# A change to a kernel

A Trainium2 kernel in raw Bass. Each change is traced through the code before it is run; then its result is given, and at the end why.

## The inputs

From the reference program:

~~~python
kernel_name = 'mk_vit_tower_cls_d2_tok_img256_r4_68784e'
~~~

The reference program's inputs, by name, type and shape:

~~~text
x: float32 [128, 1, 96, 96]
cls_tok: float32 [1, 1, 64]
L0_tok_W: float32 [7, 64]
L0_tok_b: float32 [64]
L0_attn_base_phases: float32 [2048, 64]
L0_attn_Wk1: float32 [64, 64]
L0_attn_bk1: float32 [64]
L0_attn_Wk2: float32 [64, 32]
L0_attn_bk2: float32 [32]
L0_attn_Wq1: float32 [64, 64]
L0_attn_bq1: float32 [64]
L0_attn_Wq2: float32 [64, 32]
L0_attn_bq2: float32 [32]
L0_attn_Wvc: float32 [64, 64]
L0_attn_bvc: float32 [64]
L0_attn_Wvp: float32 [64, 64]
L0_attn_bvp: float32 [64]
L0_attn_Wg1: float32 [64, 16]
L0_attn_bg1: float32 [16]
L0_attn_Wg2: float32 [16, 2]
L0_attn_bg2: float32 [2]
L0_attn_ln_g: float32 [64]
L0_attn_ln_b: float32 [64]
L0_attn_Wo: float32 [64, 64]
L0_attn_bo: float32 [64]
L0_ffn_Wg: float32 [8, 64]
L0_ffn_bg: float32 [8]
L0_ffn_W1: float32 [8, 256, 64]
L0_ffn_b1: float32 [8, 256]
L0_ffn_W2: float32 [8, 64, 256]
L0_ffn_b2: float32 [8, 64]
L1_attn_nu_log: float32 [64]
L1_attn_theta_log: float32 [64]
L1_attn_gamma_log: float32 [64]
L1_attn_B_re: float32 [64, 64]
L1_attn_B_im: float32 [64, 64]
L1_attn_C_re: float32 [64, 64]
L1_attn_C_im: float32 [64, 64]
L1_ffn_ln1_w: float32 [64]
L1_ffn_ln2_w: float32 [64]
L1_ffn_wq: float32 [64, 64]
L1_ffn_wk: float32 [32, 64]
L1_ffn_wv: float32 [32, 64]
L1_ffn_wo: float32 [64, 64]
L1_ffn_router_w: float32 [8, 64]
L1_ffn_w1: float32 [8, 170, 64]
L1_ffn_w2: float32 [8, 64, 170]
L1_ffn_w3: float32 [8, 170, 64]
~~~

## The kernel

This version passes the check below. Parts that the changes do not touch are left out, as marked.

~~~python
import numpy as np
import concourse.bass as bass
from concourse import mybir
from contextlib import ExitStack
F32 = mybir.dt.float32
F32R = mybir.dt.float32r
ALU = mybir.AluOpType
ACT = mybir.ActivationFunctionType
AX = mybir.AxisListType
B = 128
D = 64
L = 65
T = 5
NT = L // T
TOK = T * B
HALF = TOK // 2
E = 8
# ... lines 18 to 25 left out
def need(eng, sem, value):
    if not isinstance(value, int) or value > 0:
        eng.wait_ge(sem, value)
# ... lines 29 to 32 left out
        self.nc, self.ctx, self.phase, self.mine = nc, ctx, phase, []
        ctx.callback(self.hand_back)
    def sb(self, name, shape, dt=F32):
        return self.ctx.enter_context(self.nc.sbuf_tensor(f"{self.phase}_{name}", shape, dt))
    def ps(self, name, rows, cols):
        banks = -(-cols // 512)
        return self.ctx.enter_context(self.nc.psum_tensor(f"{self.phase}_{name}", [rows, banks * 512], F32))
    def sems(self, names):
        new = [self.nc.alloc_semaphore(f"{self.phase}_{n}") for n in names.split()]
        self.mine += new
        return new
# ... lines 44 to 48 left out
        self.eng, self.sem, self.total, self.k, self.i, self.per = eng, sem, 0, 0, 0, 0
    def enter(self, i, per):
        self.i, self.per, self.k = i, per, 0
    def leave(self, steps):
        assert self.k == self.per, (self.k, self.per)
        self.total, self.i, self.k, self.per = self.total + steps * self.per, 0, 0, 0
    def leave_straight(self):
        assert not self.per
        self.total, self.k = self.total + self.k, 0
    def link(self, ins):
        ins.then_inc(self.sem, 1)
        self.k += 1
        self.eng.wait_ge(self.sem, self.i * self.per + (self.total + self.k))
# ... lines 62 to 64 left out
        mine = self.i * self.per + (self.total + self.k)
        yield
        self.eng.wait_ge(self.sem, mine)
def norm_statistics(dve, chain, src, cen, sq, stats, rstd_asked, eps=EPS_LN):
    mean, var = stats[:, 0, :], stats[:, 1, :]
    chain.link(dve.tensor_reduce(mean, src, axis=AX.X, op=ALU.add))
# ... lines 71 to 73 left out
    chain.link(dve.tensor_reduce(var, sq, axis=AX.X, op=ALU.add))
# ... lines 75 to 90 left out
EARLY = dict(rowsT=32, ident=B, tokW=512, tokb=512, cls=D, wkq1=128, wkq2=128, bkq2=1, wg1=16, wg2=32, bg2=2, bo0=D, wvc=D,
             wvp=128, phase=L, wo0=128, lng=1, lnb=1, stack2=D, quarter=1, half_pi=1,
             feat_sign=1, sin_scale=1, sin_bias=1, causal0=L, pos_norm=L, descend=T * E)
MIDDLE = dict(up0=CH0 * SPLIT, down0=2 * E * D, gate0=E, gbias0=E, b1=CH0, b2=E // 2)
LATE = dict(up1=2 * CH1 * SPLIT, down1=2 * E * D, gate1=E, ln1=1, ln2=1,
            bN=D, gam=1, nu=1, theta=1, cT=D, c_sign=1, rotJ=128,
            wqx=128, wkx=128, fold=128, ropeq=L, ropek=L, wv=32, wvh=128, wo1=D, mask1=L)
def columns(widths):
    out, at = {}, 0
    for name, w in widths.items():
        out[name] = slice(at, at + w)
        at += w
    return out, at
def tokenizer(nc, x, dram_early, dram_middle, dram_late, early, middle, late, h, minus_half, nT, late_in):
# ... lines 105 to 108 left out
    ec, _ = columns(EARLY)
    with ExitStack() as ctx:
        def sb(name, shape, dt=F32):
            return ctx.enter_context(nc.sbuf_tensor(name, shape, dt))
        def sem(name):
            return ctx.enter_context(nc.semaphore(name))
        images = [sb(f"images{n}", [IMG, GROUP, IMG]) for n in range(GROUPS)]
        filtered = [sb(f"filtered{k}", [128, QUADS, IMG]) for k in range(2)]
        Y = sb("rows_done", [IMG, NR, B])
        Z = sb("maps", [128, GRID * B])
        psF = [ctx.enter_context(nc.psum_tensor(f"ps_rows{k}", [128, 512], F32)) for k in range(2)]
        psT = [ctx.enter_context(nc.psum_tensor(f"ps_turned{k}", [IMG, QUADS, 128], F32)) for k in range(2)]
# ... lines 121 to 124 left out
        rows_mm, rows_out, turned, turned_out = (sem(n) for n in ("rows_mm", "rows_out", "turned", "turned_out"))
# ... lines 126 to 131 left out
            def _(sp):
                sp.dma_start(early[:, first], dram_early[:, first]).then_inc(rows_in, 16)
                for n in range(GROUPS):
                    sp.dma_start(images[n][:, :, :], x[:, n * GROUP:(n + 1) * GROUP, :]).then_inc(x_in[n], 16)
                sp.dma_start(early[:, rest], dram_early[:, rest]).then_inc(early_in, 16)
            @block.gpsimd
            def _(pool):
                pool.memset(minus_half[:, :], -0.5).then_inc(half_set, 1)
                pool.wait_ge(half_set, 1)
                pool.memset(nT[D:, :], 1.0).then_inc(ones, 1)
                pool.wait_ge(early_in, 16)
                pool.dma_start(middle[:, :], dram_middle).then_inc(late_in, 16)
                pool.dma_start(late[:, :], dram_late).then_inc(late_in, 16)
# ... lines 145 to 154 left out
                def turn(n):
                    pe.wait_ge(rows_out, n + 1)
                    need(pe, turned_out, n - 1)
                    for b in range(QUADS):
                        last = pe.transpose(psT[n % 2][:, b, :], filtered[n % 2][:, b, :], early[:, ec["ident"]])
                    last.then_inc(turned, 1)
# ... lines 161 to 182 left out
            def _(act):
                for n in range(GROUPS):
                    act.wait_ge(rows_mm, n + 1)
                    need(act, turned, n - 1)
                    act.copy(filtered[n % 2][:, :, :].rearrange("p b c -> p (b c)"),
                             psF[n % 2][:, 0:QUADS * IMG]).then_inc(rows_out, 1)
                for half in range(2):
                    act.wait_ge(cols_mm, half + 1)
                    act.copy(Z[:, half * 512:(half + 1) * 512], psZ[:, half * 512:(half + 1) * 512]).then_inc(cols_out, 1)
            @block.vector
            def _(dve):
                for n in range(GROUPS):
                    dve.wait_ge(turned, n + 1)
                    into = Y[:, :, n * GROUP:(n + 1) * GROUP].rearrange("c r (q b) -> c r q b", q=QUADS)
                    dve.tensor_copy(into, psT[n % 2][:, :, :].rearrange("c b (q r) -> c r q b", r=NR)).then_inc(turned_out, 1)
                dve.wait_ge(early_in, 16)
                dve.tensor_copy(h[:, 0, :], early[:, ec["cls"]]).then_inc(cls_out, 1)
                for i in range(GRID):
                    dve.wait_ge(tok_mm, i + 1)
                    dve.tensor_tensor(h[:, 1 + GRID * i:1 + GRID * (i + 1), :].rearrange("p j d -> p (j d)"),
                                      psH[i % 2][:, :], early[:, ec["tokb"]], ALU.add).then_inc(tok_out, 1)
def tiles(t, g):
    return t[:, bass.ds(g * TOK, TOK)]
def pieces():
    return [(0, 512), (512, TOK - 512)]
def attention0(nc, early, h, n_all, minus_half, nT, late_in):
    c, _ = columns(EARLY)
    with ExitStack() as ctx:
        sb = Room(nc, ctx, "attention0").sb
# ... lines 212 to 219 left out
def project0(nc, early, c, h, minus_half, nT, phi, gate_diff):
    NG = 16
    with ExitStack() as ctx:
        room = Room(nc, ctx, "project0")
        sb, ps = room.sb, room.ps
# ... lines 225 to 230 left out
        psT, psA, psB, psG = ps("psT", D, TOK), ps("psA", 128, TOK), ps("psB", 128, TOK), ps("psG", B, T * NG)
# ... lines 232 to 240 left out
            def _(pool):
                def add_norm(g):
                    pool.wait_ge(n_set, g + 1)
                    pool.tensor_tensor(moved[:, :, :], n_tile[g % 2][:, :, :],
                                       early[:, c["bo0"]].unsqueeze(1).to_broadcast([B, T, D]), ALU.add).then_inc(moved_set, 1)
                    pool.wait_ge(moved_set, g + 1)
                    tile = h[:, g * T:(g + 1) * T, :]
                    pool.tensor_tensor(tile, tile, moved[:, :, :], ALU.add).then_inc(added, 1)
                    pool.wait_ge(added, g + 1)
                pool.memset(first[:, 0:1], 0.0).then_inc(first_set, 1)
                for g in range(NT):
                    rstd_step(pool, stats[g % 3], minus_half, rstd_asked, rstd, g + 1)
                    if g >= 2:
                        add_norm(g - 2)
                add_norm(NT - 2)
                add_norm(NT - 1)
# ... lines 257 to 350 left out
                        last = pe.transpose(psT[:, t * B:(t + 1) * B], n_tile[g % 2][:, t, :], early[:, c["ident"]])
# ... lines 352 to 387 left out
    for part in two_pi:
# ... lines 389 to 394 left out
        room = Room(nc, ctx, "content0")
        sb, ps = room.sb, room.ps
# ... lines 397 to 407 left out
        def batches(t, i, rows=slice(0, 64)):
# ... lines 409 to 411 left out
            def _(pool):
                pool.memset(kf[64:, :, :], 0.0).then_inc(c_blank, 1)
                pool.memset(qf[64:, :, :], 0.0).then_inc(c_blank, 1)
                pool.memset(val[64:, :, :], 0.0).then_inc(c_blank, 1)
                pool.memset(score[64:, :, :], 0.0).then_inc(c_blank, 1)
# ... lines 417 to 509 left out
def combine0(nc, early, c, h, nT, content, gates, cs, cs_diag, late_in):
    W = 8
    TILES = [(0, 1)] + [(1 + W * k, W) for k in range((L - 1) // W)]
    N = len(TILES)
    with ExitStack() as ctx:
        room = Room(nc, ctx, "combine0")
        sb, ps = room.sb, room.ps
# ... lines 517 to 521 left out
        halves = sb("halves", [B, W])
        psP = ps("psP", 128, W * B)
        psC, psQ, psW = ([ps(f"{name}{k}", B, W * D) for k in range(n)] for name, n in (("psC", 1), ("psQ", 2), ("psW", 1)))
        psN = ps("psN", 128, W // 2 * B)
        psC, psQ, psW = ([x[:, :].rearrange("b (t d) -> b t d", d=D) for x in y] for y in (psC, psQ, psW))
# ... lines 527 to 530 left out
        ident = early[:, c["ident"]]
        def over(x, n):
            return x[:, 0:n].unsqueeze(2).to_broadcast([B, n, D])
        with nc.Block() as block:
            @block.gpsimd
            def _(pool):
                pool.memset(halves[:, :], -0.5).then_inc(half_set, 1)
                pool.wait_ge(half_set, 1)
                for g, (t0, n) in enumerate(TILES):
                    pool.wait_ge(rstd_asked, g + 1)
                    pool.tensor_tensor(stats[g % 2][:, 2, 0:n], stats[g % 2][:, 1, 0:n], halves[:, 0:n], ALU.pow).then_inc(rstd, 1)
                pool.wait_ge(late_in, 32)
            @block.vector
            def _(dve):
                chain = Chain(dve, step)
                def sums(g):
# ... lines 547 to 550 left out
                    for k in range(n):
# ... lines 552 to 554 left out
                        else:
                            ins = dve.scalar_tensor_tensor(z[g % 2][:, k, :], values, turn, before, ALU.mult, ALU.add)
# ... lines 557 to 640 left out
            def _(pe):
# ... lines 642 to 663 left out
                def turn(g):
                    n = TILES[g][1]
                    pe.wait_ge(normed_set, g + 1)
                    need(pe, NT_set, g)
                    if n == 1:
                        last = pe.transpose(psN[0:D, 0:B], normed[g % 2][:, 0, :], ident)
                    else:
                        for k in range(n // 2):
                            last = pe.transpose(psN[:, k * B:(k + 1) * B],
                                                normed[g % 2][:, 2 * k:2 * k + 2, :].rearrange("b t d -> b (t d)"), ident)
                    last.then_inc(N_mm, 1)
# ... lines 675 to 703 left out
    for at, (values, place, top) in enumerate(((val, first, m1), (left, second, m2))):
        over = lambda x: x.unsqueeze(2).to_broadcast([B, T, E])
        yield from chain.spread(dve.tensor_reduce(top, values, axis=AX.X, op=ALU.max))
        yield from chain.spread(dve.tensor_tensor(eq, values, over(top), ALU.is_equal))
        yield from chain.spread(dve.tensor_tensor(ranked, eq, descend, ALU.mult))
        yield from chain.spread(dve.tensor_reduce(best, ranked, axis=AX.X, op=ALU.max))
# ... lines 710 to 713 left out
def over_bodies(eng, body, chain=None, per=0):
# ... lines 715 to 719 left out
    if chain is not None:
        chain.leave(1)
    for g in range(1, NT - 1):
# ... lines 723 to 729 stand in the diff
    PAIRS = E // 2
    KINDS = 1 + layer
    chunks = CHUNKS0 if layer == 0 else CHUNKS1
    units = [(p, half, chunk) for p in range(PAIRS) for half in range(2) for chunk in chunks[p]]
# ... lines 734 to 736 left out
    col_of, piece_ends, at = {}, [], 0
    for p in range(PAIRS):
        for kind in range(KINDS):
# ... lines 740 to 765 left out
    with ExitStack() as ctx:
        room = Room(nc, ctx, f"moe{layer}")
        sb, ps = room.sb, room.ps
        w_hi, w_lo = sb("w_hi", [128, NUP], F32R), sb("w_lo", [128, NUP], F32R)
        w_gate = sb("w_gate", [128, 2 * E], F32R)
        nTr = [sb(f"nT_parts{k}", [128, TOK], F32R) for k in range(2)]
        nrm, split = sb("nrm", [B, T, D]), sb("split", [B, T, 128])
        cen, sq, stats = sb("cen", [B, T, D]), sb("sq", [B, T, D]), sb("stats", [B, 3, T])
        hid = [sb(f"hid{k}", [128, HALF]) for k in range(NHID)]
# ... lines 775 to 780 stand in the diff
        tiny = {k: sb("r_" + k, [B, T]) for k in "m0 m1 m2 best diff ex den rec w2 sum".split()}
        psU = [ps(f"psU{k}", 128, HALF) for k in range(4 if layer == 0 else 5)]
        psY = ps("psY", 128, 1024)[:, :].rearrange("p (x n) -> p x n", x=2)[:, :, 0:HALF]
# ... lines 784 to 798 stand in the diff
            else:
                need(eng, hid_act, g * ACT_PER + (act_upto[u] - (ACT_PER if u < 0 else 0)))
        def wait_ring(eng, g, u):
# ... lines 802 to 821 stand in the diff
            @block.gpsimd
            def _(pool):
# ... lines 824 to 856 stand in the diff
                scale = late[:, c["ln2"]] if layer == 1 else 1.0
                begin = 0
                for end in piece_ends:
                    cols = slice(up_cols.start + begin, up_cols.start + end)
                    act.activation(w_hi[:, begin:end], late[:, cols], ACT.Copy, scale=scale).then_inc(w_hi_set, 1)
                    begin = end
                act.activation(w_gate[:, 0:E], late[:, gate_cols], ACT.Copy, scale=scale).then_inc(w_hi_set, 1)
                def high_parts(g):
                    act.wait_ge(n_set, g + 1)
                    need(act, T_mm, g * len(TURNS))
                    act.copy(split[:, :, 0:D].bitcast(F32R), nrm[:, :, :]).then_inc(hi_set, 1)
                def keep_transposed(g, slot, part):
                    t0, t1 = TURNS[part]
# ... lines 870 to 875 stand in the diff
                        act.activation(tiny["ex"][:, :], tiny["diff"][:, :], ACT.Exp).then_inc(exp_set, 1)
                    else:
                        act.activation(small["prob"][:, :, :], small["d"][:, :, :], ACT.Tanh, scale=0.5).then_inc(exp_set, 1)
# ... lines 879 to 885 stand in the diff
                    else:
                        ins = act.copy(dst, psY)
                    ins.then_inc(y_out, 1)
                def evict(g, u):
                    if layer == 1:
                        act.wait_ge(up_mm, g * UPG + (u + 1))
                        bank = gate_bank[u]
                        before = [v for v in range(u) if gate_bank[v] == bank]
                        wait_evicted(act, g, before[-1] if before else max(v for v in range(UPG) if gate_bank[v] == bank) - UPG)
# ... lines 895 to 900 left out
                                       bias=late[:, c["b1"]][:, k:k + 1]).then_inc(hid_act, 1)
# ... lines 902 to 907 stand in the diff
                            if p > 0:
                                read_y(g, slot, p - 1)
                            elif before:
                                read_y(g - 1, 1 - slot, PAIRS - 1)
# ... lines 912 to 926 left out
            def _(dve):
                chain = Chain(dve, step)
                def norm(g):
# ... lines 930 to 938 left out
                    dve.tensor_scalar(var, var, 1.0 / D, EPS_LN if layer == 0 else EPS_RMS, ALU.mult, ALU.add).then_inc(rstd_asked, 1)
# ... lines 940 to 969 left out
                def end_routing(g):
                    dst = weights[:, bass.ds(g * T, T), :]
                    if layer == 0:
# ... lines 973 to 978 left out
                        dve.tensor_tensor(dst, S["first"], S["second"], ALU.add).then_inc(routed, 1)
                    else:
# ... lines 981 to 996 left out
                        yield from chain.spread(dve.tensor_reduce(V["w2"], S["first"], axis=AX.X, op=ALU.add))
                        yield from chain.spread(dve.scalar_tensor_tensor(V["den"], V["sum"], 1e-9, V["w2"], ALU.mult, ALU.add))
                        yield from chain.spread(dve.reciprocal(V["rec"], V["den"]))
                        dve.tensor_tensor(dst, S["first"], over(V["rec"]), ALU.mult).then_inc(routed, 1)
# ... lines 1001 to 1014 stand in the diff
                        dve.wait_ge(gate_mm, g * UPG + (u + 1))
# ... lines 1016 to 1024 left out
                def body(g, slot, before, front):
                    work = {"a": ask_routing(g), "e": end_routing(g)}
                    if front:
# ... lines 1028 to 1037 stand in the diff
                    for left in work.values():
                        for _ in left:
                            pass
                chain.enter(0, NORM_STEPS)
# ... lines 1042 to 1044 left out
                begin = 0
                for n, end in enumerate(piece_ends + [NUP + E]):
# ... lines 1047 to 1057 left out
                    begin = end
                for _ in first:
                    pass
                chain.leave(1)
                over_bodies(dve, body, chain, NORM_STEPS + ASK_STEPS + END_STEPS)
# ... lines 1063 to 1068 stand in the diff
            def _(pe):
                def transposes(g, part):
                    t0, t1 = TURNS[part]
# ... lines 1072 to 1078 stand in the diff
                        last = pe.transpose(psM[:, (t - t0) * B:(t - t0 + 1) * B], split[:, t, :], ident)
# ... lines 1080 to 1086 stand in the diff
                    last.then_inc(L_mm, 1)
                def up(g, slot, u, first_tile=False):
                    p, half, chunk = units[u]
                    moving = nTr[slot][:, half * HALF:(half + 1) * HALF]
                    if u == 0 or layer == 1 and half == 1 and units[u - 1][1] == 0:
                        pe.wait_ge(nTr_set, g * len(TURNS) + (half + 1 if layer == 1 else 1))
# ... lines 1093 to 1100 left out
                    for psum, kind, done in turns:
                        if kind == 1:
                            before = [v for v in range(u) if gate_bank[v] == gate_bank[u]]
                            wait_evicted(pe, g, before[-1] if before else
# ... lines 1105 to 1109 left out
                def down(g, p):
# ... lines 1111 to 1113 left out
                    if layer == 0:
                        wait_evicted(pe, g, max(u for u in range(last_unit) if on_dve[u] != on_dve[last_unit]))
                    w = late[:, down_cols].rearrange("p (n d) -> p n d", d=D)
                    for half, side, u, block_at, start, stop in downs(p):
# ... lines 1118 to 1127 stand in the diff
                    last.then_inc(out_mm, 1)
                def body(g, slot, before, front):
                    for p, k, u in places():
                        up(g, slot, u, not before)
# ... lines 1132 to 1137 left out
                        if k == DOWN:
                            if p > 0:
# ... lines 1140 to 1151 stand in the diff
                            transposes(g + 1, 1)
                for part in range(len(TURNS)):
                    transposes(0, part)
# ... lines 1155 to 1160 stand in the diff
    c, ec = columns(LATE)[0], columns(EARLY)[0]
    W = 2 * D
    with ExitStack() as ctx:
        room = Room(nc, ctx, "recur")
        sb, ps = room.sb, room.ps
        ex, theta, gam = sb("ex", [128, 1]), sb("theta", [128, 1]), sb("gam", [128, 1])
        ang, turns, trig, mod = sb("ang", [128, 2 * T]), sb("turns", [128, T]), sb("trig", [128, 2, T]), sb("mod", [128, T])
        part, lam = [sb(f"part{k}", [128, W]) for k in range(2)], sb("lambda", [128, T, W])
        in_w, out_w = sb("in_w", [128, D]), sb("out_w", [128, (T + 1) * D])
        into, through, last_through = sb("into", [128, 3 * W]), sb("through", [128, T * D]), sb("last_through", [128, D])
        n_tile, nT = [sb(f"n_tile{k}", [B, T, D]) for k in range(2)], [sb(f"nT{k}", [128, 3, B]) for k in range(2)]
# ... lines 1172 to 1176 left out
        (step, exps, ang_set, trig_set, tg_set, part_set, lam_set, in_set, out_mm, out_set, into_mm, into_set, through_mm,
         through_set, zeros, cen_set, sq_set, rstd_asked, rstd, n_set, T_mm, nT_set, S_mm, s_set, Y_mm, added) = room.sems(
            "step exps ang_set trig_set tg_set part_set lam_set in_set out_mm out_set into_mm into_set through_mm "
            "through_set zeros cen_set sq_set rstd_asked rstd n_set T_mm nT_set S_mm s_set Y_mm added")
        ident = early[:, ec["ident"]]
        powers = early[:, ec["descend"]][:, E - T:E]
        with nc.Block() as block:
            @block.gpsimd
            def _(pool):
                pool.memset(into[0:D, 2 * W:], 0.0).then_inc(zeros, 1)
                pool.memset(last_through[0:D, :], 0.0).then_inc(zeros, 1)
                pool.wait_ge(zeros, 2)
                pool.memset(through[D:, 0:D], 0.0).then_inc(zeros, 1)
                pool.wait_ge(zeros, 3)
                for g in range(NT):
                    rstd_step(pool, stats[g % 3], minus_half, rstd_asked, rstd, g + 1)
# ... lines 1193 to 1354 left out
def attention1(nc, late, early, h, x, minus_half):
    with ExitStack() as ctx:
        sb = Room(nc, ctx, "attention1").sb
        nT, qx, kx = sb("nT", [128, L * B]), sb("queries", [128, L * B]), sb("keys", [128, L * B])
# ... lines 1359 to 1365 stand in the diff
        room = Room(nc, ctx, "project1")
        sb, ps = room.sb, room.ps
        cen, stats = [sb(f"cen{k}", [B, T, D]) for k in range(3)], [sb(f"stats{k}", [B, 5, T]) for k in range(3)]
        sq, halves = sb("sq", [B, T, D]), sb("halves", [B, 2 * T])
        n_tile, k_parts = [sb(f"n_tile{k}", [B, T, D]) for k in range(2)], [sb(f"k_parts{k}", [128, TOK]) for k in range(2)]
        psT, psQ, psK, psF = ps("psT", 128, TOK), ps("psQ", 128, TOK), ps("psK", 128, TOK), ps("psF", 128, TOK)
        (step, half_set, cen_set, sq_set, factors_asked, factors, x_set, n_set, T_mm, nT_set, Q_mm, q_set, K_mm, k_parts_set,
         F_mm, k_set, V_mm, side_set, blank) = room.sems(
# ... lines 1374 to 1376 left out
        def at(t, g):
            return t[:, g * TOK:(g + 1) * TOK]
        with nc.Block() as block:
            @block.gpsimd
            def _(pool):
                pool.memset(halves[:, :], -0.5).then_inc(half_set, 1)
                pool.wait_ge(half_set, 1)
                for g in range(NT):
                    pool.memset(nT[D:, g * TOK:(g + 1) * TOK], 0.0).then_inc(blank, 1)
                    pool.wait_ge(blank, g + 1)
                    pool.wait_ge(factors_asked, 2 * g + 2)
                    two = stats[g % 3][:, 3:5, :].rearrange("b x t -> b (x t)")
                    pool.tensor_tensor(two, stats[g % 3][:, 1:3, :].rearrange("b x t -> b (x t)"), halves[:, :],
                                       ALU.pow).then_inc(factors, 1)
                    pool.wait_ge(factors, g + 1)
            @block.vector
            def _(dve):
# ... lines 1394 to 1400 left out
                def variance(g):
                    total, var, both = stats[g % 3][:, 0, :], stats[g % 3][:, 1, :], stats[g % 3][:, 2, :]
# ... lines 1403 to 1477 left out
                        last = pe.transpose(psT[0:D, t * B:(t + 1) * B], n_tile[g % 2][:, t, :], early[:, ec["ident"]])
# ... lines 1479 to 1511 left out
def heads1(nc, late, early, nT, qx, kx, sides):
    c, ec = columns(LATE)[0], columns(EARLY)[0]
    BF16 = mybir.dt.bfloat16
    HL = NH * L
    TQ = L - 1
    QUAD = 4
    NQ = B // QUAD
    PER = BG // QUAD
    with ExitStack() as ctx:
        room = Room(nc, ctx, "heads1")
        sb, ps = room.sb, room.ps
# ... lines 1523 to 1526 left out
        top, total, inv = ([sb(f"{name}{k}", [128, 2 * NH]) for k in range(2)] for name in ("top", "total", "inv"))
# ... lines 1528 to 1539 left out
        with nc.Block() as block:
            @block.gpsimd
            def _(pool):
                def keys(i):
                    need(pool, S_mm, (i - 1) * PER)
                    for hd in range(NH):
                        rows = slice(32 * hd, 32 * hd + 32)
                        ins = pool.tensor_copy(kb[i % 2][rows, :, hd, :].rearrange("p b t -> p t b"),
                                               by_token(kx)[rows, :, i * BG:(i + 1) * BG])
                    ins.then_inc(kb_set, 1)
                    pool.wait_ge(kb_set, i + 1)
                for i in range(NBG):
                    if i < 2:
                        pool.memset(kb[i][:, :, :, :], 0.0).then_inc(zeroed, 1)
                        pool.wait_ge(zeroed, i + 1)
                    keys(i)
# ... lines 1556 to 1570 left out
                def turn(q):
                    pe.wait_ge(prob_set, q + 1)
                    need(pe, pT_set, q * 2)
                    for pair in range(2):
                        for hd in range(NH):
                            last = pe.transpose(psP[:, pair, hd * 128:(hd + 1) * 128], prob[q % 3][:, pair * NH + hd, :],
                                                early[:, ec["ident"]])
                        last.then_inc(P_mm, 1)
# ... lines 1579 to 1612 left out
                dve.tensor_copy(unit[:, :], early[:, ec["ident"]][:, 0:TQ]).then_inc(consts, 1)
# ... lines 1614 to 1640 left out
            def _(act):
# ... lines 1642 to 1649 left out
                def keep_turned(q):
                    need(act, O_mm, q - 1)
                    for pair in range(2):
                        act.wait_ge(P_mm, q * 2 + (pair + 1))
                        act.copy(probT[q % 2][0:L, pair, :, :].rearrange("s h t -> s (h t)"), psP[:, pair, :]).then_inc(pT_set, 1)
                def keep_outputs(q):
                    act.wait_ge(O_mm, q + 1)
                    into = nT[:, :].rearrange("p (t b) -> p b t", b=B)[:, q * QUAD:(q + 1) * QUAD, 1:]
                    act.copy(into, psO[:, 0:QUAD * TQ].rearrange("p (b t) -> p b t", t=TQ)).then_inc(y_set, 1)
                act.wait_ge(consts, 6)
                for q in range(NQ + 4):
# ... lines 1661 to 1664 left out
                    if q < NQ:
                        exponential(q)
                        if q % PER == 0:
# ... lines 1668 to 1701 stand in the diff
            return ctx.enter_context(nc.sbuf_tensor(name, shape, dt))
        early = sb("early", [128, columns(EARLY)[1]])
        late = sb("late", [128, columns(LATE)[1]])
        h = sb("h", [B, L, D])
# ... lines 1706 to 1724 stand in the diff
    w = np.maximum(0.0, 1.0 - np.abs(at[:, None] - np.arange(n)[None, :]) / scale)
    return w / w.sum(axis=1, keepdims=True)
# ... lines 1727 to 1733 left out
def shape_constants():
# ... lines 1735 to 1737 left out
    rows = np.concatenate([m2 @ lo2 @ lo1, m2 @ hi2 @ lo1, m1 @ lo1, m1 @ hi1])
# ... lines 1739 to 1763 left out
def packed(widths, parts):
    cols, total = columns(widths)
    out = np.zeros((128, total), np.float32)
    for name, at in cols.items():
# ... lines 1768 to 1815 left out
        cols = []
# ... lines 1817 to 1831 left out
        for kind, w in enumerate((f["w1"], f["w3"])):
# ... lines 1833 to 1850 left out
~~~

## The check

Each version is built for the chip and then run in the instruction-level simulator with its race detector on. The run must end, and the outputs must be finite and agree with the reference within bounds. A version can fail by a data race, a semaphore race, a deadlock, NaN or inf, wrong values, a read of memory that it has not written, or a refusal by the build. The simulator fills memory that was never written with NaN and refuses most reads of bytes that still belong to an earlier tile.

## Change 1, to the kernel above

~~~diff
--- before.py
+++ after.py
@@ -723,7 +723,7 @@
         counted(0, 1, lambda: body(g, g % 2, True, True))
         if chain is not None:
             chain.leave(1)
-def moe(nc, layer, late, early, src, resid, out, minus_half):
+def moe(nc, layer, late, early, src, resid, out, minus_half, scratch):
     c, ec = columns(LATE if layer else MIDDLE)[0], columns(EARLY)[0]
     up_cols, down_cols, gate_cols = (c[f"{k}{layer}"] for k in ("up", "down", "gate"))
     NUP = up_cols.stop - up_cols.start
@@ -775,6 +775,8 @@
         sil = [sb(f"silu{k}", [128, HALF]) for k in range(3)] if layer else None
         y = [sb(f"y{k}", [128, PAIRS, TOK]) for k in range(2)]
         scaled = sb("scaled", [B, T, E * D])
+        weightsT, wide = sb("weightsT", [T * E, B]), sb("wide", [128, PAIRS, TOK])
+        total, both = [sb(f"total{k}", [128, TOK]) for k in range(2)], sb("both", [B, T, D])
         sum4, sum2, sum1 = sb("sum4", [B, T, 4 * D]), sb("sum2", [B, T, 2 * D]), sb("sum1", [B, T, D])
         weights = sb("weights", [B, L, E])
         small = {k: sb("r_" + k, [B, T, E]) for k in "val eq ranked left first second d prob".split()}
@@ -784,15 +786,18 @@
         MBANKS = 2 - layer
         psM = ps("psM", 128, MBANKS * 512)
         LOGITS_AT = TOK if layer == 0 else 128
+        WT_AT = 768 if layer == 0 else 256
+        weights_ps = psM[0:T * E, WT_AT:WT_AT + B]
         logits_ps = psM[:, LOGITS_AT:LOGITS_AT + 2 * T * E].rearrange("b (t x e) -> b t e x", x=2, e=E)
         (step, w_hi_set, w_lo_set, rstd_asked, rstd, n_set, hi_set, lo_set, T_mm, nTr_set, L_mm,
          L_read, exp_asked, exp_set, routed, up_mm, gate_mm, hid_act, hid_dve, down_mm, y_out, out_mm, scaled_set,
-         summed, added, stored, pool_step, act_taken) = room.sems(
+         summed, added, stored, pool_step, act_taken, wT_set, wT_out, wide_in, total_set, back_mm, back_read) = room.sems(
             "step w_hi_set w_lo_set rstd_asked rstd n_set hi_set lo_set T_mm nTr_set L_mm "
             "L_read exp_asked exp_set routed up_mm gate_mm hid_act hid_dve down_mm y_out out_mm scaled_set "
-            "summed added stored pool_step act_taken")
+            "summed added stored pool_step act_taken wT_set wT_out wide_in total_set back_mm back_read")
         ident = early[:, ec["ident"]]
         TURNS = [(0, T)] if layer == 0 else [(0, 4), (4, T)]
+        PARTS = len(TURNS)
         def wait_evicted(eng, g, u):
             if on_dve[u]:
                 need(eng, hid_dve, g * DVE_PER + (dve_upto[u] - (DVE_PER if u < 0 else 0)))
@@ -802,20 +807,18 @@
             need(eng, down_mm, g * PAIRS + (units[u][0] - 1))
         if layer == 0:
             LOGITS, DOWN = (0, 2), 4
-            OUTS = [(0, 7), (1, 2), (1, 7), (2, 2), (2, 6)]
+            BACK, READ = [(1, 4)], [(1, 6)]
             TURN = [(3, 2)]
-            WEIGH = [(0, 7), (1, 3), (1, 7), (2, 3), (2, 7)]
-            HI, KEEP, EXP = (1, 5), [(3, 2)], (3, 0)
+            KEEP_W, HI, KEEP, EXP = (0, 4), (1, 5), [(3, 2)], (3, 0)
             NORM_STEPS, ASK_STEPS, END_STEPS = 5, TOP_TWO_LINKS + 1, 5
             SLOTS = {(0, 4): "aannnnnn", (1, 4): "naaaaaa", (2, 4): "naaaaaaa", (3, 4): "eeeeee"}
         else:
-            LOGITS, DOWN = (0, 0), 1
-            OUTS = [(0, 3), (1, 0), (1, 3), (2, 0), (2, 2)]
+            LOGITS, DOWN = (0, 2), 1
+            BACK, READ = [(1, 1), (2, 1)], [(1, 2), (2, 2)]
             TURN = [(3, 1), (3, 3)]
-            WEIGH = OUTS
-            HI, KEEP, EXP = (1, 3), [(3, 1), (3, 3)], (0, 3)
+            KEEP_W, HI, KEEP, EXP = (0, 3), (1, 3), [(3, 1), (3, 3)], (0, 5)
             NORM_STEPS, ASK_STEPS, END_STEPS = 2, 2, 18
-            SLOTS = {(0, 1): "aaaannn", (1, 1): "neeeeee", (2, 1): "neeeeee", (3, 1): "eeeeeee"}
+            SLOTS = {(0, 3): "aaaannn", (1, 1): "neeeeee", (2, 1): "neeeeee", (3, 1): "eeeeeee"}
         def places():
             return [(p, k, first_of[p] + k) for p in range(PAIRS) for k in range(2 * len(chunks[p]))]
         with nc.Block() as block:
@@ -824,33 +827,63 @@
                 chain = Chain(pool, pool_step)
                 def deviation(g):
                     rstd_step(pool, stats, minus_half, rstd_asked, rstd, g + 1)
-                def add_up(g):
+                def add_back(n):
+                    pool.wait_ge(back_read, PARTS * (n + 1))
+                    tile = resid[:, n * T:(n + 1) * T, :]
+                    pool.tensor_tensor(tile, tile, both[:, :, :], ALU.add).then_inc(added, 1)
+                    pool.wait_ge(added, n + 1)
+                def weigh_wide(n):
+                    mine, into = y[n % 2], total[n % 2]
+                    pool.wait_ge(wide_in, 32 * (n + 1))
+                    pool.wait_ge(y_out, PAIRS * (n + 1))
+                    for p in range(PAIRS):
+                        chain.link(pool.tensor_tensor(mine[:, p, :], mine[:, p, :], wide[:, p, :], ALU.mult))
+                        if p == 1:
+                            need(pool, back_mm, PARTS * (n - 1))
+                            chain.link(pool.tensor_tensor(into[:, :], mine[:, 0, :], mine[:, 1, :], ALU.add))
+                        elif p == 2:
+                            chain.link(pool.tensor_tensor(into[:, :], into[:, :], mine[:, 2, :], ALU.add))
+                    pool.tensor_tensor(into[:, :], into[:, :], mine[:, PAIRS - 1, :], ALU.add).then_inc(total_set, 1)
+                def add_last(g):
                     for t in range(T):
-                        pool.wait_ge(scaled_set, g * T + (t + 1))
+                        pool.wait_ge(scaled_set, t + 1)
                         chain.link(pool.tensor_tensor(sum4[:, t, :], scaled[:, t, 0:4 * D], scaled[:, t, 4 * D:8 * D], ALU.add))
-                        pool.sem_inc(summed, 1)
                         chain.link(pool.tensor_tensor(sum2[:, t, :], sum4[:, t, 0:2 * D], sum4[:, t, 2 * D:4 * D], ALU.add))
                         chain.link(pool.tensor_tensor(sum1[:, t, :], sum2[:, t, 0:D], sum2[:, t, D:2 * D], ALU.add))
-                    tile = resid[:, bass.ds(g * T, T), :]
+                    tile = resid[:, g * T:(g + 1) * T, :]
                     pool.tensor_tensor(tile, tile, sum1[:, :, :], ALU.add).then_inc(added, 1)
                     pool.wait_ge(added, g + 1)
                 deviation(0)
-                deviation(1)
-                with pool.Fori(1, NT - 1) as g:
-                    chain.enter(g - 1, 3 * T)
-                    deviation(g + 1)
-                    add_up(g - 1)
-                chain.leave(NT - 2)
-                for g in (NT - 2, NT - 1):
-                    chain.enter(0, 3 * T)
-                    add_up(g)
-                    chain.leave(1)
+                for g in range(NT):
+                    if g < NT - 1:
+                        deviation(g + 1)
+                    if g >= 2:
+                        add_back(g - 2)
+                    if g >= 1:
+                        weigh_wide(g - 1)
+                add_back(NT - 2)
+                add_last(NT - 1)
             @block.sync
             def _(sp):
+                def widen(n):
+                    sp.wait_ge(wT_set, n + 1)
+                    need(sp, wide_in, 32 * n)
+                    sp.dma_start(scratch.rearrange("e t b -> t e b"), weightsT[:, :]).then_inc(wT_out, 16)
+                    sp.wait_ge(wT_out, 16 * (n + 1))
+                    need(sp, total_set, n)
+                    for side in range(2):
+                        rows = scratch.rearrange("(p s) t b -> s p (t b)", s=2)[side:side + 1]
+                        sp.dma_start(wide[D * side:D * side + D, :, :], rows.to_broadcast([D, PAIRS, TOK])).then_inc(wide_in, 16)
+                def store(g):
+                    sp.wait_ge(added, g + 1)
+                    sp.dma_start(out[:, g * T:(g + 1) * T, :], resid[:, g * T:(g + 1) * T, :]).then_inc(stored, 16)
+                for n in range(NT - 1):
+                    widen(n)
+                    if layer == 1 and n >= 1:
+                        store(n - 1)
                 if layer == 1:
-                    with sp.Fori(0, NT) as g:
-                        sp.wait_ge(added, g + 1)
-                        sp.dma_start(out[:, bass.ds(g * T, T), :], resid[:, bass.ds(g * T, T), :]).then_inc(stored, 16)
+                    store(NT - 2)
+                    store(NT - 1)
                     sp.wait_ge(stored, 16 * NT)
             @block.scalar
             def _(act):
@@ -870,6 +903,10 @@
                     act.wait_ge(T_mm, g * len(TURNS) + (part + 1))
                     take_waits(act, act_taken)
                     act.copy(nTr[slot][:, t0 * B:t1 * B], psM[:, 0:(t1 - t0) * B]).then_inc(nTr_set, 1)
+                def keep_weights(n):
+                    act.wait_ge(L_mm, n + 2)
+                    need(act, wT_out, 16 * n)
+                    act.copy(weightsT[:, :], weights_ps).then_inc(wT_set, 1)
                 def exponentials(g):
                     act.wait_ge(exp_asked, g + 1)
                     if layer == 0:
@@ -879,7 +916,7 @@
                 def read_y(g, slot, p):
                     act.wait_ge(down_mm, g * PAIRS + (p + 1))
                     if p == 0:
-                        need(act, out_mm, (g - 1) * T)
+                        need(act, total_set, g - 1)
                     dst = y[slot][:, p, :].rearrange("d (x n) -> d x n", x=2)
                     if layer == 0:
                         ins = act.activation(dst, psY, ACT.Identity, bias=late[:, c["b2"]][:, p:p + 1])
@@ -902,6 +939,8 @@
                 def body(g, slot, before, front):
                     for p, k, u in places():
                         evict(g, u)
+                        if before and (p, k) == KEEP_W:
+                            keep_weights(g - 1)
                         if layer == 1 and front and (p, k) == KEEP[0]:
                             keep_transposed(g + 1, 1 - slot, 0)
                         if k == DOWN:
@@ -1001,14 +1040,19 @@
                     yield
                     dve.wait_ge(routed, g + 1)
                 def weigh(g, t):
-                    dve.wait_ge(out_mm, g * T + (t + 1))
-                    if t == 0:
-                        need(dve, summed, g * T)
+                    dve.wait_ge(out_mm, t + 1)
                     bank = 512 * (t % MBANKS)
                     dve.tensor_tensor(scaled[:, t, :].rearrange("b (e d) -> b e d", e=E),
                                       psM[:, bank:bank + E * D].rearrange("b (e d) -> b e d", e=E),
                                       weights[:, bass.ds(g * T + t, 1), :].squeeze(1).unsqueeze(2).to_broadcast([B, E, D]),
                                       ALU.mult).then_inc(scaled_set, 1)
+                def read_back(n, part):
+                    t0, t1 = TURNS[part]
+                    dve.wait_ge(back_mm, PARTS * n + (part + 1))
+                    if part == 0:
+                        need(dve, added, n)
+                    halves = psM[:, 0:(t1 - t0) * 128].rearrange("b (t s d) -> b t d s", s=2, d=D)
+                    dve.tensor_reduce(both[:, t0:t1, :], halves, axis=AX.X, op=ALU.add).then_inc(back_read, 1)
                 def evict(g, u):
                     if layer == 1:
                         dve.wait_ge(hid_act, g * UPG + (u + 1))
@@ -1028,10 +1072,8 @@
                         work["n"] = norm(g + 1)
                     for p, k, u in places():
                         evict(g, u)
-                        if before:
-                            for t in range(T):
-                                if WEIGH[t] == (p, k):
-                                    weigh(g - 1, t)
+                        if g >= 2 and (p, k) in READ:
+                            read_back(g - 2, READ.index((p, k)))
                         for kind in SLOTS.get((p, k), ""):
                             if kind in work:
                                 next(work[kind], None)
@@ -1063,6 +1105,8 @@
                 chain.enter(0, ASK_STEPS + END_STEPS)
                 body(NT - 1, 0, True, False)
                 chain.leave(1)
+                for part in range(PARTS):
+                    read_back(NT - 2, part)
                 for t in range(T):
                     weigh(NT - 1, t)
             @block.tensor
@@ -1072,7 +1116,8 @@
                     pe.wait_ge(lo_set, g + 1)
                     need(pe, L_read, g)
                     if part == 0:
-                        need(pe, scaled_set, (g - 1) * T)
+                        need(pe, back_read, PARTS * (g - 2))
+                        need(pe, wT_set, g - 1)
                     else:
                         pe.wait_ge(nTr_set, g * len(TURNS) + part)
                     for t in range(t0, t1):
@@ -1080,7 +1125,9 @@
                     last.then_inc(T_mm, 1)
                 def logits(g, slot):
                     pe.wait_ge(nTr_set, (g + 1) * len(TURNS))
-                    need(pe, scaled_set, (g - 1) * T)
+                    if g >= 1:
+                        pe.wait_ge(routed, g)
+                        pe.transpose(weights_ps, weights[:, (g - 1) * T:g * T, :].rearrange("b t e -> b (t e)"), ident)
                     for t in range(T):
                         at = LOGITS_AT + t * 2 * E
                         last = pe.matmul(psM[:, at:at + 2 * E], nTr[slot][:, t * B:(t + 1) * B], w_gate[:, :], start=True, stop=True)
@@ -1118,10 +1165,22 @@
                         last = pe.matmul(psY[64 * side:64 * side + 64, half, :], w[:, block_at, :], hid[hid_of[u]][:, :],
                                          start=start, stop=stop)
                     last.then_inc(down_mm, 1)
+                def back(n, part):
+                    t0, t1 = TURNS[part]
+                    if part == 0:
+                        pe.wait_ge(total_set, n + 1)
+                        pe.wait_ge(L_read, min(n + 3, NT))
+                        pe.wait_ge(wT_set, min(n + 2, NT - 1))
+                    else:
+                        pe.wait_ge(back_read, PARTS * n + part)
+                    for t in range(t0, t1):
+                        last = pe.transpose(psM[:, (t - t0) * 128:(t - t0 + 1) * 128], total[n % 2][:, t * B:(t + 1) * B], ident)
+                    last.then_inc(back_mm, 1)
                 def token_major(g, slot, t):
                     if t == 0:
                         pe.wait_ge(y_out, (g + 1) * PAIRS)
-                    need(pe, scaled_set, g * T + max(t + 1 - MBANKS, 0))
+                        pe.wait_ge(back_read, PARTS * (NT - 1))
+                    need(pe, scaled_set, max(t + 1 - MBANKS, 0))
                     for p in range(PAIRS):
                         at = 512 * (t % MBANKS) + p * 128
                         last = pe.transpose(psM[:, at:at + 128], y[slot][:, p, t * B:(t + 1) * B], ident)
@@ -1140,12 +1199,8 @@
                                 down(g, p - 1)
                             elif before:
                                 down(g - 1, PAIRS - 1)
-                        if before:
-                            for t in range(T):
-                                if OUTS[t] == (p, k):
-                                    if t == 0:
-                                        pe.wait_ge(L_read, g + 1)
-                                    token_major(g - 1, 1 - slot, t)
+                        if g >= 2 and (p, k) in BACK:
+                            back(g - 2, BACK.index((p, k)))
                         if layer == 0 and front and (p, k) == TURN[0]:
                             transposes(g + 1, 0)
                         if layer == 1 and front and (p, k) == TURN[1]:
@@ -1155,6 +1210,8 @@
                 over_bodies(pe, body)
                 body(NT - 1, 0, True, False)
                 down(NT - 1, PAIRS - 1)
+                for part in range(PARTS):
+                    back(NT - 2, part)
                 for t in range(T):
                     token_major(NT - 1, 0, t)
 def recurrence(nc, late, early, h, minus_half):
@@ -1359,7 +1416,7 @@
         sides = sb("values_side", [128, B // 4, L])
         project1(nc, late, early, h, x, minus_half, nT, qx, kx, sides)
         heads1(nc, late, early, nT, qx, kx, sides)
-        output1(nc, late, h, x, nT)
+        output1(nc, late, early, h, x, nT)
 def project1(nc, late, early, h, x, minus_half, nT, qx, kx, sides):
     c, ec = columns(LATE)[0], columns(EARLY)[0]
     with ExitStack() as ctx:
@@ -1668,34 +1725,61 @@
                             keep_values(q // PER)
                 act.wait_ge(first_mm, 1)
                 act.copy(nT[:, 0:B], psO[:, 0:B]).then_inc(first_set, 1)
-def output1(nc, late, h, x, yT):
-    c, _ = columns(LATE)
+def output1(nc, late, early, h, x, yT):
+    c, ec = columns(LATE)[0], columns(EARLY)[0]
+    PAIRS = [(2 * k, 2 if 2 * k + 1 < NT else 1) for k in range((NT + 1) // 2)]
+    NPAIR = len(PAIRS)
     with ExitStack() as ctx:
         room = Room(nc, ctx, "output1")
-        psW = [room.ps(f"psW{k}", B, T * D) for k in range(4)]
-        W_mm, x_set, h_set = room.sems("W_mm x_set h_set")
-        def flat(a, g):
-            return a[:, g * T:(g + 1) * T, :].rearrange("b t d -> b (t d)")
+        sides = [room.sb(f"sides{k}", [128, TOK]) for k in range(2)]
+        psA, psB = ([room.ps(f"{name}{k}", 128, TOK) for k in range(2)] for name in ("psA", "psB"))
+        A_mm, sides_set, B_mm, x_set, h_set = room.sems("A_mm sides_set B_mm x_set h_set")
+        ident = early[:, ec["ident"]]
         with nc.Block() as block:
             @block.tensor
             def _(pe):
-                for g in range(NT):
-                    need(pe, x_set, g - 3)
+                def project(k):
+                    g, n = PAIRS[k]
+                    need(pe, sides_set, k - 1)
+                    for begin, cols in pieces():
+                        for s in range(n):
+                            at = (g + s) * TOK + begin
+                            last = pe.matmul(psA[k % 2][D * s:D * s + D, begin:begin + cols], late[:, c["wo1"]],
+                                             yT[:, at:at + cols], start=True, stop=True)
+                    last.then_inc(A_mm, 1)
+                def turn(k):
+                    rows = D * PAIRS[k][1]
+                    pe.wait_ge(sides_set, k + 1)
+                    need(pe, x_set, k - 1)
                     for t in range(T):
-                        at = (g * T + t) * B
-                        last = pe.matmul(psW[g % 4][:, t * D:(t + 1) * D], yT[:, at:at + B], late[:, c["wo1"]],
-                                         start=True, stop=True)
-                    last.then_inc(W_mm, 1)
+                        last = pe.transpose(psB[k % 2][:, t * 128:t * 128 + rows], sides[k % 2][0:rows, t * B:(t + 1) * B],
+                                            ident[0:rows, 0:rows])
+                    last.then_inc(B_mm, 1)
+                project(0)
+                for k in range(1, NPAIR):
+                    project(k)
+                    turn(k - 1)
+                turn(NPAIR - 1)
+            @block.scalar
+            def _(act):
+                for k in range(NPAIR):
+                    rows = D * PAIRS[k][1]
+                    act.wait_ge(A_mm, k + 1)
+                    need(act, B_mm, k - 1)
+                    act.copy(sides[k % 2][0:rows, :], psA[k % 2][0:rows, 0:TOK]).then_inc(sides_set, 1)
             @block.vector
             def _(dve):
-                for g in range(NT):
-                    dve.wait_ge(W_mm, g + 1)
-                    dve.tensor_tensor(flat(x, g), flat(x, g), psW[g % 4][:, 0:T * D], ALU.add).then_inc(x_set, 1)
-                    if g > 0:
-                        dve.wait_ge(x_set, g)
-                        dve.tensor_tensor(flat(h, g - 1), flat(h, g - 1), flat(x, g - 1), ALU.add).then_inc(h_set, 1)
-                dve.wait_ge(x_set, NT)
-                dve.tensor_tensor(flat(h, NT - 1), flat(h, NT - 1), flat(x, NT - 1), ALU.add).then_inc(h_set, 1)
+                for k, (g, n) in enumerate(PAIRS):
+                    tile = x[:, g * T:(g + n) * T, :].rearrange("b (s t) d -> b t s d", t=T)
+                    turned = psB[k % 2][:, 0:T * 128].rearrange("b (t s d) -> b t s d", s=2, d=D)[:, :, 0:n, :]
+                    dve.wait_ge(B_mm, k + 1)
+                    dve.tensor_tensor(tile, tile, turned, ALU.add).then_inc(x_set, 1)
+            @block.gpsimd
+            def _(pool):
+                for k, (g, n) in enumerate(PAIRS):
+                    tile = slice(g * T, (g + n) * T)
+                    pool.wait_ge(x_set, k + 1)
+                    pool.tensor_tensor(h[:, tile, :], h[:, tile, :], x[:, tile, :], ALU.add).then_inc(h_set, 1)
 def program(nc, x, early_d, middle_d, late_d, out, phases=99):
     with ExitStack() as ctx:
         def sb(name, shape, dt=F32):
@@ -1706,19 +1790,20 @@
         n_all = sb("n_all", [B, L, D])
         minus_half = sb("minus_half", [B, T])
         late_in = ctx.enter_context(nc.semaphore("late_in"))
+        scratch = nc.dram_tensor("routing_weights", (E, T, B), F32, kind="Internal").ap()
         with nc.sbuf_tensor("middle", [128, columns(MIDDLE)[1]], F32) as middle:
             with nc.sbuf_tensor("attention0_nT", [128, L * B], F32) as nT:
                 tokenizer(nc, x, early_d, middle_d, late_d, early, middle, late, h, minus_half, nT, late_in)
                 if phases > 1:
                     attention0(nc, early, h, n_all, minus_half, nT, late_in)
             if phases > 2:
-                moe(nc, 0, middle, early, h, h, None, minus_half)
+                moe(nc, 0, middle, early, h, h, None, minus_half, scratch)
         if phases > 3:
             recurrence(nc, late, early, h, minus_half)
         if phases > 4:
             attention1(nc, late, early, h, n_all, minus_half)
         if phases > 5:
-            moe(nc, 1, late, early, n_all, h, out, minus_half)
+            moe(nc, 1, late, early, n_all, h, out, minus_half, scratch)
 def resize_matrix(n):
     scale = n / GRID
     at = (np.arange(GRID) + 0.5) * scale - 0.5
~~~

### Trace

1. The diff, in order.
   - `moe` gains `scratch`, with new SBUF `weightsT`, `wide`, `total`, `both`.
   - `weights_ps` is a 40 by 128 region of `psM`; six new semaphores.
   - The slot tables are rewritten; layer 1 moves `LOGITS` to (0,2) and `EXP` to (0,5).
   - Pool: `add_up` becomes `add_back`, `weigh_wide`, `add_last`.
   - SP: `widen` and straight-line `store`.
   - ACT: `keep_weights`; `read_y` waits `total_set`.
   - DVE: `read_back`; `weigh` only for the last tile.
   - PE: weight transpose in `logits`, `back`, changed waits.
   - `output1`: pairs of tiles, through `sides`, `psA`, `psB`; h add moved to Pool.
   - `program`: DRAM `scratch`.

2. Space. Added per partition: `weightsT` 512 B, `wide` 4*640*4 = 10240, `total` 5120, `both` 1280, about 17 KB. The full total cannot be formed, because NHID and CH1 stand in left-out lines. `output1` PSUM: 640 columns take 2 banks, four tensors, exactly 8. `moe` adds no bank.

3. `psM` geometry. Layer 0: transposes 0:640, logits 640:720, weights 768:896, inside 1024. Layer 1, one bank: part 0 of a transpose covers 0:512, part 1 0:128, logits 128:208, weights 256:384. Regions overlap in time slots, so the waits decide.

4. Are the `psM` uses ordered? Layer 0, body g=5: `logits(5)` waits `nTr_set`, so ACT has read the transposes. `back(3)` waits `total_set` 4, `L_read` min(6,13) = 6 and `wT_set` 5, so logits 5 and weights 4 are both read. `transposes(6)` then needs `back_read` 1*4 (n=0..3), `L_read` 6, `wT_set` 5. Layer 1 doubles the back counts, and `back(n,1)` waits `back_read` 2n+1. Closed for the middle.

5. Tail: `back(11,0)` follows `back(10)` with no transposes between and no `back_read` wait of its own. Can it overwrite what DVE is reading? It waits `total_set` 12. Pool at g=12 runs `add_back(10)`, which waits `back_read` PARTS*11, before `weigh_wide(11)`. That increment therefore comes after the read. `token_major` t=0 waits `back_read` PARTS*12, and later t that reuse a bank wait `scaled_set`. Closed by Pool's own waits.

6. First trips: g=0 has no back, no keep, no weight transpose. At g=1 `logits(1)` waits `routed` 1 and transposes tile 0; `keep_weights(0)` waits `L_mm` 2; `widen(0)` waits `wT_set` 1. `back(0)` runs in body 2 after `total_set` 1. Last: `keep_weights(11)` waits `L_mm` 13, which body 12 gives; SP runs `widen` 0..11. Counts agree.

7. Pool buffers. `weigh_wide(n)` waits `wide_in` 32(n+1): two DMAs of 16 each, full. Every mult and partial add is linked; the last add carries `total_set`. `total[n%2]` is rewritten only after `back_mm` PARTS*(n-1), the count for back(0..n-2). ACT rewrites `y[slot]` after `total_set` g-1, so weigh_wide(g-2) has finished. `wide` is rewritten after `total_set` n. `both` is rewritten after `added` n. `weightsT` waits `wT_out` 16n.

8. DRAM. The store into `scratch` waits `wide_in` 32n, so both earlier reads have landed; the reads wait `wT_out` in full, as the Trainium skill's DMA page demands of a DMA reading another's output. The store pairs a [5,8,128] view with a [40,128] tile. The element order is t, e, b on both sides, 5120 elements; the printed lines show no shape check. `rows` gives expert 2p+s to partitions 64s onward, matching `token_major`'s (e d) order. Values hold.

9. Deadlock? Body g: PE `logits(g)` waits `routed` g, given by DVE in body g-1, where `work` is drained. DVE body g-1 needs only PE body g-1. Pool iteration g: `deviation(g+1)` needs norm(g+1) in body g; `add_back(g-2)` needs back(g-2), which needs `total_set` g-1 from iteration g-1; `weigh_wide(g-1)` needs y_out completed early in body g and `widen(g-1)`. SP reaches `widen(g-1)` after `store(g-3)`, whose `added` comes from iteration g-1. No cycle.

10. Layer 1 places: does (0,5) exist? `CHUNKS1` is left out. The old `OUTS` (0,3), (1,0), (1,3), (2,0) step evenly by 3 only when a pair has 6 places, which suggests three chunks. The lines do not settle it; if it did not exist, DVE would wait on `exp_set` for ever.

11. PE order against readers: DVE (1,6) in layer 0 reads what PE placed at (1,4), needing `L_read` from DVE's earlier "a" slots at (0,4). Layer 1 reads at (1,2) and (2,2) after back at (1,1) and (2,1). Orders agree.

12. ACT `keep_weights(g-1)` and DVE's logits read both become free at `L_mm` g+1 and touch one bank (layer 0 bank 1; layer 1 the only bank), partitions 0..39 shared. No printed line orders them. Do two reads count? The Trainium skill's PSUM page says reads against reads on one bank and quadrant raise a collision on silicon. The bytes are disjoint and neither writes, so memory contents are not raced; whether the detector models a read pair is not shown. This stays open.

13. `output1`. `PAIRS` runs (0,2)..(10,2),(12,1), seven. `project(k)` needs `sides_set` k-1 (psA k-2 read); ACT needs `B_mm` k-1; `turn(k)` needs `x_set` k-1. For k=6, rows=64, identity 64 by 64, and DVE reads `0:n` with n=1, so unwritten psB columns are skipped. Each matmul and transpose stays in one bank: 512 plus 128 columns, t=4 at 512. DVE takes one PSUM input with three free dims. Pool adds only SBUF operands after `x_set` k+1.

14. Legality elsewhere: `weights_ps` is PE-written fp32 and ACT-read; Pool touches no PSUM; `tensor_reduce` is fp32 over s. The logits' `start=True` clears bits, not data, so `weights_ps` keeps its values.

15. Weighing: the waits close every write-read pair traced. The riskiest new access is `back` overwriting `psM`, closed by `pe.wait_ge(wT_set, min(n + 2, NT - 1))` with its `L_read` wait and Pool's order in the tail. The remaining doubts are the ACT and DVE reads of one bank, and the unprinted `CHUNKS1`. The forecast is a pass, with a bank conflict as the main alternative.

Verdict before the run: it passes the check (chance of passing: 68 in 100).

### Result

The version failed with a data race.

~~~text
PsumBankConflict: PSUM bank conflict (core 0): Activation READ(moe0_psM) and the earlier DVE READ(moe0_psM) both use PSUM bank 7, partitions 0-31, and nothing orders them: the earlier instruction is DVE instruction #423 and engine Activation is only synchronized with DVE instructions through #420.
Prior Instruction I-4276 : DVE TensorReduce wait:S[moe0_L_mm]>=2 out=[dt.float32@moe0_r_val_set:[[40, 128], [1, 40]]] in=[dt.float32@moe0_psM_set+640:[[1024, 128], [16, 5], [1, 8], [8, 2]]] op=AluOpType.add axis=AxisListType.X  update:S[moe0_L_read]++1
Current Instruction I-3209 : ACT TensorCopy wait:S[moe0_L_mm]>=2 out=[dt.float32@moe0_weightsT_set:[[128, 40], [1, 128]]] in=[dt.float32@moe0_psM_set+768:[[1024, 40], [1, 128]]]  update:S[moe0_wT_set]++1
~~~

## Trying a fix

Step 12 left this open. In `moe0`, `act.wait_ge(L_mm, n + 2)` with n = 0 and DVE's logits reduce both wait only for `moe0_L_mm` at 2. ACT reads from column 768 and DVE from 640, in one bank and partitions 0-31. ACT must wait for `L_read` n + 2.

~~~diff
--- before.py
+++ after.py
@@ -906,4 +906,5 @@
                 def keep_weights(n):
                     act.wait_ge(L_mm, n + 2)
+                    act.wait_ge(L_read, n + 2)
                     need(act, wT_out, 16 * n)
                     act.copy(weightsT[:, :], weights_ps).then_inc(wT_set, 1)
~~~

`L_read` n + 2 orders both layers' weight reads after DVE's logits reads, and the last, n = 11, asks 13, which body 12 gives. DVE starts its reads at (0,4) or (0,3), where ACT calls `evict` before `keep_weights`, so no cycle shows. `back` and `transposes` already wait `wT_set`, which keeps later DVE reads behind ACT. The left-out routing lines, place (0,5) and layer 1, which the failing run may not have reached, remain the risks; a pass is likely. Chance of passing: 79 in 100.

The patched version passed the check.

The run confirms that ordering ACT's weight read after DVE's logits read lets both layers through, with place (0,5) causing no hang; it does not test layer 1's wait alone, and the patched version was not run on a chip. The patch cures the fault: it rules out the overlap of those two reads, and ACT's later instructions stand behind the same wait. No other printed place needs the same wait. The forecast named the left-out routing lines as a risk rather than resting on a guess at them.

## Why change 1 failed

The deciding rule is that two engines may not touch one PSUM bank and quadrant together, even to read disjoint columns. The Trainium skill's PSUM page gives it, and says that ScalarE and VectorE reads measured this way raised `PSUM_COLLISION`, mostly with wrong data. Before the change the printed ACT read of `psM`, in `keep_transposed`, waited `T_mm`, and `transposes` waited `L_read`, so it stayed clear of DVE's logits reads.

The trace in hindsight. Step 12 found the pair and quoted the rule that reads against reads collide, then left it open because the detector's handling was not shown. Step 15 called `back` overwriting `psM` the riskiest new access and forecast a pass, with a bank conflict as the main alternative.

The PSUM page had already settled it for the chip: disjoint columns and read pairs both collide. The check's list does not name a PSUM bank conflict; the result shows that its race detector counts one as a data race, read pairs included. The shared `L_mm` wait and the offsets 640 and 768, both above 512, together with that rule, were enough to make a failure the likelier forecast. Step 3 said "the waits decide", but step 4 checked those waits only for writers against readers.

Step 12's layer 1 claim follows from the same lines: 128:208 and 256:384 share the only bank. No run shows that conflict, since layer 0 failed first. Step 10's doubt about `EXP` (0,5) did not materialise: the patched version keeps it and does not hang. Step 9 was wrong to say that a DVE body needs only the PE body of the same number: `read_back` also waits for Pool's `added`, and in layer 1 `evict` waits for ACT's `hid_act`. This did not decide the result, since the patched version ends.

To carry over. When a change adds a PSUM access on one engine, compare its bank and quadrants, not its bytes, with those of every other engine's accesses, reads included. Where a pair shares a bank and a quadrant, some chain of waits must order the two; a wait of both for the same matmul semaphore count does not.
